# Wait carriers moved from per-engine registers to a small SBUF cell updated by engine instructions, in the projection, shift, edge and routing-norm phases

A Trainium2 kernel in raw Bass, reviewed for correctness before it was run.

## The reference

~~~python
import numpy as np
import jax
import jax.numpy as jnp
def _softmax(x, axis=-1):
    return jax.nn.softmax(x, axis=axis)
def _gelu(x):
    return jax.nn.gelu(x, approximate=True)
def _silu(x):
    return jax.nn.silu(x)
def _sigmoid(x):
    return jax.nn.sigmoid(x)
def _layernorm(x, axis=-1, eps=1e-05):
    m = jnp.mean(x, axis=axis, keepdims=True)
    v = jnp.var(x, axis=axis, keepdims=True)
    return (x - m) / jnp.sqrt(v + eps)
def _scatter_add(tgt, idx, src, axis=0):
    return tgt.at[idx].add(src)
def _segment_sum(src, seg, n):
    return jax.ops.segment_sum(src, seg, n)
kernel_name = 'mk_gnn_ffn_d1_gnn_r8_ce1056'
def setup_inputs(seed: int=0):
    np.random.seed(seed)
    _w = jnp.asarray
    def _rec_inputs():
        import jax
        import jax.numpy as jnp
        _gk = jax.random.key(seed)
        x = -0.0003713 + 1 * jax.random.normal(jax.random.fold_in(_gk, 1), (6250, 256), jnp.float32)
        src = jax.random.randint(jax.random.fold_in(_gk, 2), (200000,), 0, 6250, jnp.int32)
        dst = jax.random.randint(jax.random.fold_in(_gk, 3), (200000,), 0, 6250, jnp.int32)
        _o = jnp.argsort(dst, stable=True)
        src = src[_o]
        dst = dst[_o]
        return (x, src, dst)
    x, src, dst = _rec_inputs()
    def _L0_gnn_setup():
        import jax, jax.numpy as jnp
        import numpy as np
        N = 6250
        E = 100000
        IN = 256
        HID = 64
        HEADS = 4
        OUT = 256
        NEG_SLOPE = 0.2
        def _gat_layer(x, src, dst, W, a_src, a_dst, b, heads, concat):
            n = x.shape[0]
            h = (x @ W).reshape(n, heads, -1)
            al_s = jnp.einsum('nhf,hf->nh', h, a_src)
            al_d = jnp.einsum('nhf,hf->nh', h, a_dst)
            e = jax.nn.leaky_relu(al_s[src] + al_d[dst], NEG_SLOPE)
            m = jax.lax.stop_gradient(jax.ops.segment_max(e, dst, num_segments=n))
            ex = jnp.exp(e - m[dst])
            denom = jax.ops.segment_sum(ex, dst, num_segments=n)
            alpha = ex / (denom[dst] + 1e-16)
            out = jax.ops.segment_sum(h[src] * alpha[:, :, None], dst, num_segments=n)
            out = out.reshape(n, -1) if concat else out.mean(axis=1)
            return out + b
        key = jax.random.key(seed)
        ks = jax.random.split(key, 12)
        s = 0.1
        return {'x': jax.random.normal(ks[0], (N, IN), jnp.float32), 'edge_index': jax.random.randint(ks[1], (2, E), 0, N, dtype=jnp.int32), 'W1': jax.random.normal(ks[2], (IN, HEADS * HID), jnp.float32) * s, 'att_src1': jax.random.normal(ks[3], (HEADS, HID), jnp.float32) * s, 'att_dst1': jax.random.normal(ks[4], (HEADS, HID), jnp.float32) * s, 'b1': jnp.zeros((HEADS * HID,), jnp.float32), 'W2': jax.random.normal(ks[5], (HEADS * HID, OUT), jnp.float32) * s, 'att_src2': jax.random.normal(ks[6], (1, OUT), jnp.float32) * s, 'att_dst2': jax.random.normal(ks[7], (1, OUT), jnp.float32) * s, 'b2': jnp.zeros((OUT,), jnp.float32)}
    _L0_gnn_all = _L0_gnn_setup()
    _L0_gnn_in = {k: v for k, v in _L0_gnn_all.items() if k in ('W1', 'att_src1', 'att_dst1', 'b1', 'W2', 'att_src2', 'att_dst2', 'b2')}
    del _L0_gnn_all
    def _L0_ffn_setup():
        import jax, jax.numpy as jnp
        import numpy as np
        B, T, D, H, E = (16, 512, 256, 512, 8)
        key = jax.random.key(seed)
        ks = jax.random.split(key, 5)
        x = jax.random.normal(ks[0], (B, T, D), dtype=jnp.float32)
        gate_w = jax.random.normal(ks[1], (D, E), dtype=jnp.float32) * 0.02
        gate_b = jnp.zeros((E,), dtype=jnp.float32)
        W1 = jax.random.normal(ks[2], (E, D, H), dtype=jnp.float32) * 0.02
        b1 = jnp.zeros((E, H), dtype=jnp.float32)
        W2 = jax.random.normal(ks[3], (E, H, D), dtype=jnp.float32) * 0.02
        b2 = jnp.zeros((E, D), dtype=jnp.float32)
        return {'x': x, 'gate_w': gate_w, 'gate_b': gate_b, 'W1': W1, 'b1': b1, 'W2': W2, 'b2': b2}
    _L0_ffn_all = _L0_ffn_setup()
    _L0_ffn_in = {k: v for k, v in _L0_ffn_all.items() if k in ('gate_w', 'gate_b', 'W1', 'b1', 'W2', 'b2')}
    del _L0_ffn_all
    return {'x': x, 'src': src, 'dst': dst, 'L0_gnn_W1': _L0_gnn_in['W1'], 'L0_gnn_att_src1': _L0_gnn_in['att_src1'], 'L0_gnn_att_dst1': _L0_gnn_in['att_dst1'], 'L0_gnn_b1': _L0_gnn_in['b1'], 'L0_gnn_W2': _L0_gnn_in['W2'], 'L0_gnn_att_src2': _L0_gnn_in['att_src2'], 'L0_gnn_att_dst2': _L0_gnn_in['att_dst2'], 'L0_gnn_b2': _L0_gnn_in['b2'], 'L0_ffn_gate_w': _L0_ffn_in['gate_w'], 'L0_ffn_gate_b': _L0_ffn_in['gate_b'], 'L0_ffn_W1': _L0_ffn_in['W1'], 'L0_ffn_b1': _L0_ffn_in['b1'], 'L0_ffn_W2': _L0_ffn_in['W2'], 'L0_ffn_b2': _L0_ffn_in['b2']}
def reference(x, src, dst, L0_gnn_W1, L0_gnn_att_src1, L0_gnn_att_dst1, L0_gnn_b1, L0_gnn_W2, L0_gnn_att_src2, L0_gnn_att_dst2, L0_gnn_b2, L0_ffn_gate_w, L0_ffn_gate_b, L0_ffn_W1, L0_ffn_b1, L0_ffn_W2, L0_ffn_b2):
    import jax
    import jax.numpy as jnp
    def _L0_gnn_ref(x, edge_index, W1, att_src1, att_dst1, b1, W2, att_src2, att_dst2, b2):
        import jax, jax.numpy as jnp
        import numpy as np
        N = 6250
        E = 100000
        IN = 256
        HID = 64
        HEADS = 4
        OUT = 256
        NEG_SLOPE = 0.2
        def _gat_layer(x, src, dst, W, a_src, a_dst, b, heads, concat):
            n = x.shape[0]
            h = (x @ W).reshape(n, heads, -1)
            al_s = jnp.einsum('nhf,hf->nh', h, a_src)
            al_d = jnp.einsum('nhf,hf->nh', h, a_dst)
            e = jax.nn.leaky_relu(al_s[src] + al_d[dst], NEG_SLOPE)
            m = jax.lax.stop_gradient(jax.ops.segment_max(e, dst, num_segments=n))
            ex = jnp.exp(e - m[dst])
            denom = jax.ops.segment_sum(ex, dst, num_segments=n)
            alpha = ex / (denom[dst] + 1e-16)
            out = jax.ops.segment_sum(h[src] * alpha[:, :, None], dst, num_segments=n)
            out = out.reshape(n, -1) if concat else out.mean(axis=1)
            return out + b
        n = x.shape[0]
        loop = jnp.arange(n, dtype=edge_index.dtype)
        ei = jnp.concatenate([edge_index, jnp.stack([loop, loop])], axis=1)
        src, dst = (ei[0], ei[1])
        h = _gat_layer(x, src, dst, W1, att_src1, att_dst1, b1, HEADS, True)
        h = jax.nn.elu(h)
        out = _gat_layer(h, src, dst, W2, att_src2, att_dst2, b2, 1, False)
        return out
    def _L0_ffn_ref(x, gate_w, gate_b, W1, b1, W2, b2):
        import jax, jax.numpy as jnp
        import numpy as np
        B, T, D, H, E = (16, 512, 256, 512, 8)
        Bb, Tt, Dd = x.shape
        Ee = gate_w.shape[1]
        xf = x.reshape(-1, Dd)
        N = xf.shape[0]
        logits = xf @ gate_w + gate_b
        probs = jax.nn.softmax(logits, axis=-1)
        top2_vals, top2_idx = jax.lax.top_k(probs, 2)
        cw = jnp.zeros((N, Ee), dtype=xf.dtype).at[jnp.arange(N)[:, None], top2_idx].add(top2_vals)
        def step(acc, params):
            w1, bb1, w2, bb2, we = params
            h = jax.nn.gelu(xf @ w1 + bb1, approximate=False)
            y = h @ w2 + bb2
            return (acc + we[:, None] * y, None)
        out, _ = jax.lax.scan(step, jnp.zeros_like(xf), (W1, b1, W2, b2, cw.T))
        return out.reshape(Bb, Tt, Dd)
    edge_index = jnp.stack([src, dst])
    x = x + _L0_gnn_ref(_layernorm(x, axis=-1), edge_index, L0_gnn_W1, L0_gnn_att_src1, L0_gnn_att_dst1, L0_gnn_b1, L0_gnn_W2, L0_gnn_att_src2, L0_gnn_att_dst2, L0_gnn_b2)
    x = x + _L0_ffn_ref(_layernorm(x, axis=-1)[None], L0_ffn_gate_w, L0_ffn_gate_b, L0_ffn_W1, L0_ffn_b1, L0_ffn_W2, L0_ffn_b2)[0]
    return x
_drawn_inputs = setup_inputs
def setup_inputs(seed=0):
    import zlib
    import numpy as np
    out = dict(_drawn_inputs(seed))
    spreads = {'L0_gnn_b1': (0.0, 0.1),
     'L0_gnn_b2': (0.0, 0.1),
     'L0_ffn_gate_b': (0.0, 0.463),
     'L0_ffn_b1': (0.0, 0.8),
     'L0_ffn_b2': (0.0, 0.329)}
    factors = {'L0_ffn_W1': 3.02, 'L0_ffn_W2': 2.853}
    for name, (base, spread) in spreads.items():
        noise = np.random.default_rng([zlib.crc32(name.encode()), seed]).standard_normal(out[name].shape)
        drawn = base * np.exp(spread * noise) if base else spread * noise
        out[name] = jnp.asarray(drawn.astype(out[name].dtype))
    for name, factor in factors.items():
        out[name] = (out[name] * factor).astype(out[name].dtype)
    return out
~~~

## The kernel before

This version passed the check below.

Parts that the change does not touch are left out, as marked.

~~~python
import concourse.bass as bass
from concourse import mybir
from contextlib import ExitStack
F32 = mybir.dt.float32
I32 = mybir.dt.int32
U32 = mybir.dt.uint32
ALU = mybir.AluOpType
ACT = mybir.ActivationFunctionType
AX = mybir.AxisListType
RMAX = bass.bass_isa.ReduceOp.max
P = 128
N = 6250
E = 200000
D = 256
HEADS = 4
HID = 512
EXPERTS = 8
NT = -(-N // P)
LAST = N - (NT - 1) * P
W = 256
G = W // P
WINDOWS = -(-E // W)
WROWS = -(-WINDOWS // 16) * 16
STEP_ITEMS = 4
ST = STEP_ITEMS * G
STEPS = -(-(WINDOWS + NT - 1) // (2 * STEP_ITEMS)) * 2
ITEMS = STEPS * STEP_ITEMS
BLOCKS = -(-ITEMS // P)
NOWHERE = 8191
SLOPE = 0.2
SAFE_SPREAD = 16.0
BIG = 1.0e30
SLOT_TILES = (2 * N + EXPERTS * (P - 1)) // P
SLOT_TILES += SLOT_TILES % 2
SLOTS = SLOT_TILES * P
class Done:
    def __init__(self, eng, sem, base=0):
        self.eng, self.sem, self.base, self.n = eng, sem, base, 0
    def then_wait(self, instruction, carrier=None):
        self.n += 1
        instruction.then_inc(self.sem, 1)
        self.eng.wait_ge(self.sem, self.base + self.n)
        if carrier is not None:
            carrier.after_waits()
class Carrier:
    def __init__(self, eng, name):
        reg = eng.alloc_register(name)
        eng.reg_mov(reg, 0)
        self.eng, self.reg = eng, reg
    def after_waits(self):
        self.eng.reg_add(self.reg, self.reg, 1)
def steps(eng, count, body, ways=2):
    for step in range(ways):
        body(step, step, 0)
    tail = count - ways - count % ways
    with eng.Fori(1, tail // ways) as turn:
        for way in range(ways):
            body(turn * ways + way, way, turn)
    for step in range(tail, count):
        body(step, step % ways, step // ways)
def number(step):
    return isinstance(step, int)
def early(step):
    return number(step) and step < 2
def build(nc, x, src, dst, w1, a_src1, a_dst1, b1, w2, a_src2, a_dst2, b2,
          gate_w, gate_b, fw1, fb1, fw2, fb2, out):
    with ExitStack() as ctx:
        keep = Buffers(nc, ctx)
        k = keep.sb
        keep.ident = k("ident", [P, P], F32)
        keep.ones = k("ones", [P, P], F32)
        keep.col = k("col", [P, P], F32)
        keep.bank = [ctx.enter_context(nc.psum_tensor(f"bank{n}", [P, 512], F32)) for n in range(8)]
        keep.acc = k("acc", [P, NT + 1, D + HEADS], F32)
        dram = lambda name, shape, dt: nc.dram_tensor(name, shape, dt, kind="Internal").ap()
        keep.src_win = dram("src_windows", [WROWS, W], I32)
        keep.dst_win = dram("dst_windows", [WROWS, W], I32)
        keep.tile_row = dram("tile_row", [BLOCKS, P], I32)
        keep.table = [dram("table1", [NT * P, D + HEADS], F32), dram("table2", [NT * P, D + 1], F32)]
        keep.mid = dram("mid_x", [NT * P, D], F32)
        keep.sent = dram("sent", [SLOTS, D], F32)
        keep.back = dram("back", [SLOTS, D], F32)
        keep.expert_row = dram("expert_row", [1, P], I32)
        with ExitStack() as edge_ctx:
            eb = keep.within(edge_ctx)
            eb.src_idx = eb.sb("src_idx", [P, ITEMS, G], I32)
            eb.dst_loc = eb.sb("dst_loc", [P, ITEMS, G], F32)
            eb.tile_of = eb.sb("tile_of", [1, BLOCKS * P], I32)
            eb.sd = eb.sb("sd", [P, NT, 2 * HEADS], F32)
            eb.du = eb.sb("du", [P, NT + 1, 2 * HEADS], F32)
            eb.wx = eb.sb("wx", [P, 2, D + 2 * HEADS], F32)
            eb.seg = eb.sb("seg", [P, NT + 1, HEADS], F32)
            plan_phase(nc, keep, eb, src, dst)
            weights_phase(nc, keep, eb, 1, w1, a_src1, a_dst1, HEADS)
            project_phase(nc, keep, eb, 1, HEADS, x, None)
            shift_phase(nc, keep, eb, 1, HEADS)
            edge_phase(nc, keep, eb, 1, HEADS)
            weights_phase(nc, keep, eb, 2, w2, a_src2, a_dst2, 1)
            project_phase(nc, keep, eb, 2, 1, None, b1)
            shift_phase(nc, keep, eb, 2, 1)
            edge_phase(nc, keep, eb, 2, 1, clear=keep.sent)
        keep.clear_semaphores()
        with ExitStack() as ffn_ctx:
            fb = keep.within(ffn_ctx)
            fb.w1 = fb.sb("fw1", [P, EXPERTS, 2, HID], F32)
            fb.w2 = fb.sb("fw2", [P, EXPERTS, HID // P, D], F32)
            fb.b1 = fb.sb("fb1", [P, EXPERTS, HID], F32)
            fb.b2 = fb.sb("fb2", [P, EXPERTS, D], F32)
# ... lines 109 to 117 left out
class Buffers:
    def __init__(self, nc, ctx, sems=None):
        self.nc, self.ctx = nc, ctx
        self.sems = [] if sems is None else sems
    def within(self, ctx):
        return Buffers(self.nc, ctx, self.sems)
    def sb(self, name, shape, dt):
        return self.ctx.enter_context(self.nc.sbuf_tensor(name, shape, dt))
    def sem(self, name):
        self.sems.append(self.nc.alloc_semaphore(name=name))
# ... lines 128 to 132 left out
def plan_phase(nc, kp, eb, src, dst):
    main = E // W
    rest = E - main * W
    with ExitStack() as ctx:
# ... lines 137 to 174 left out
        with nc.Block() as block:
            @block.gpsimd
            def _(pool):
                done = Done(pool, pool_done)
                done.then_wait(nc.gpsimd.memset(kp.ident[:, :], 0.0))
                nc.gpsimd.affine_select(out=kp.ident[:, :], in_=kp.ident[:, :], compare_op=ALU.not_equal, fill=1.0,
                                        base=0, pattern=[[-1, P]], channel_multiplier=1).then_inc(const_done, 1)
                nc.gpsimd.iota(kp.col[:, :], [[1, P]], base=0, channel_multiplier=0,
                               allow_small_or_imprecise_dtypes=True).then_inc(const_done, 1)
                nc.gpsimd.iota(low[:, :], [[P, NT + 1]], base=0, channel_multiplier=0,
                               allow_small_or_imprecise_dtypes=True).then_inc(const_done, 1)
                nc.gpsimd.iota(item[:, :], [[P, BLOCKS]], base=0, channel_multiplier=1,
                               allow_small_or_imprecise_dtypes=True).then_inc(const_done, 1)
                pool.wait_ge(win_ready, 1)
                for blk in range(BLOCKS):
                    if blk >= 2:
                        pool.wait_ge(val_ready, 2 * (blk - 1))
                    for n, table in enumerate((kp.src_win, kp.dst_win)):
                        pool.indirect_dma_start(raw[:, blk % 2, n, :], None, table,
                                                bass.IndirectOffsetOnAxis(win_i[:, blk:blk + 1], 0)).then_inc(
                                                    raw_in[blk % 2], 16)
            @block.sync
            def _(sp):
                sp.dma_start(kp.src_win[0:main, :], src[0:main * W].rearrange("(a b) -> a b", b=W)).then_inc(
                    windows_written, 16)
                sp.dma_start(kp.dst_win[0:main, :], dst[0:main * W].rearrange("(a b) -> a b", b=W)).then_inc(
                    windows_written, 16)
                sp.dma_start(kp.src_win[main:main + 1, 0:rest], src[main * W:E].rearrange("(a b) -> a b", a=1)
                             ).then_inc(windows_written, 16)
                sp.dma_start(kp.dst_win[main:main + 1, 0:rest], dst[main * W:E].rearrange("(a b) -> a b", a=1)
                             ).then_inc(windows_written, 16)
                sp.wait_ge(pads_ready, 2)
                for table, pad in ((kp.src_win, pad_src), (kp.dst_win, pad_dst)):
                    sp.dma_start(table[main:main + 1, rest:W], pad[0:1, 0:W - rest]).then_inc(windows_written, 16)
                    sp.dma_start(table[main + 1:WROWS, :].rearrange("a b -> (a b)").rearrange("(o n) -> o n", o=1),
                                 pad[0:1, W - rest:]).then_inc(windows_written, 16)
                sp.wait_ge(windows_written, 8 * 16)
                sp.dma_start(first[:, :], kp.dst_win.rearrange("(p a) b -> p (a b)", a=7)).then_inc(first_in, 16)
                sp.wait_ge(win_ready, 1)
                for blk in range(BLOCKS):
                    sp.dma_start(kp.tile_row[blk:blk + 1, :].rearrange("o p -> p o"), tile_i[:, blk:blk + 1]
                                 ).then_inc(tile_written, 16)
                sp.wait_ge(tile_written, 16 * BLOCKS)
                sp.dma_start(eb.tile_of[:, :], kp.tile_row.rearrange("a p -> (a p)").rearrange("(o n) -> o n", o=1)
                             ).then_inc(tile_written, 16)
                sp.wait_ge(tile_written, 16 * (BLOCKS + 1))
            @block.vector
            def _(dve):
                done = Done(dve, dve_done)
                nc.vector.memset(pad_src[:, :], 0).then_inc(pads_ready, 1)
                nc.vector.memset(pad_dst[:, :], NOWHERE).then_inc(pads_ready, 1)
                nc.vector.memset(zero[:, :], 0.0)
                nc.vector.memset(eb.du[:, NT, :], 0.0)
                nc.vector.memset(kp.acc[:, NT, :], 0.0)
                done.then_wait(nc.vector.memset(kp.ones[:, :], 1.0))
                dve.wait_ge(first_in, 16)
                dve.wait_ge(const_done, 4)
                done.then_wait(nc.vector.tensor_copy(firstf[:, :], first[:, ::W]))
                done.then_wait(nc.vector.tensor_tensor(
                    below[:, :, :], firstf[:, :].unsqueeze(1).to_broadcast([rows, NT + 1, 7]),
                    low[0:rows, :].unsqueeze(2).to_broadcast([rows, NT + 1, 7]), ALU.is_lt))
                nc.vector.tensor_reduce(count[:, :], below[:, :, :], AX.X, ALU.add).then_inc(count_ready, 1)
                dve.wait_ge(c_ready, 1)
                done.then_wait(nc.vector.tensor_copy(c[:, :], kp.bank[0][:, 0:NT + 1]))
                done.then_wait(nc.vector.tensor_scalar(start[:, :], c[:, 0:NT], -1.0, 0.0, ALU.add, ALU.max))
                done.then_wait(nc.vector.tensor_tensor(length[:, :], c[:, 1:NT + 1], start[:, :], ALU.subtract))
                done.then_wait(nc.vector.tensor_tensor_scan(end[:, :], length[:, :], zero[:, :], 0.0, ALU.add, ALU.add))
                done.then_wait(nc.vector.tensor_tensor(off[:, :], c[:, 1:NT + 1], end[:, :], ALU.subtract))
                item_b = item[:, :].unsqueeze(2).to_broadcast([P, BLOCKS, NT])
                done.then_wait(nc.vector.tensor_tensor(
                    cmp[:, :, :], end[:, :].unsqueeze(1).to_broadcast([P, BLOCKS, NT]), item_b, ALU.is_le))
                done.then_wait(nc.vector.tensor_reduce(tile_f[:, :], cmp[:, :, :], AX.X, ALU.add))
                done.then_wait(nc.vector.tensor_copy(tile_i[:, :], tile_f[:, :]))
                done.then_wait(nc.vector.tensor_single_scalar(low_of[:, :], tile_f[:, :], float(P), ALU.mult))
                done.then_wait(nc.vector.tensor_tensor(
                    cmp[:, :, :], low_of[:, :].unsqueeze(2).to_broadcast([P, BLOCKS, NT]),
                    low[:, 0:NT].unsqueeze(1).to_broadcast([P, BLOCKS, NT]), ALU.is_equal))
                done.then_wait(nc.vector.tensor_tensor(
                    cmp[:, :, :], cmp[:, :, :], off[:, :].unsqueeze(1).to_broadcast([P, BLOCKS, NT]), ALU.mult))
                done.then_wait(nc.vector.tensor_reduce(win_f[:, :], cmp[:, :, :], AX.X, ALU.add))
                done.then_wait(nc.vector.tensor_tensor(win_f[:, :], win_f[:, :], item[:, :], ALU.add))
                done.then_wait(nc.vector.tensor_single_scalar(win_f[:, :], win_f[:, :], float(WROWS - 1), ALU.min))
                nc.vector.tensor_copy(win_i[:, :], win_f[:, :]).then_inc(win_ready, 1)
                for blk in range(BLOCKS):
                    dve.wait_ge(raw_in[blk % 2], 32 * (blk // 2 + 1))
                    if blk >= 2:
                        dve.wait_ge(turned, blk - 1)
                    nc.vector.tensor_copy(val[:, blk % 2, 0, :], raw[:, blk % 2, 0, :]).then_inc(val_ready, 1)
                    nc.vector.tensor_scalar(val[:, blk % 2, 1, :], raw[:, blk % 2, 1, :], low_of[:, blk:blk + 1],
# ... lines 264 to 342 left out
def project_phase(nc, kp, eb, layer, heads, x, bias):
    table = kp.table[layer - 1]
    R = D + heads
    C = D + 2 * heads
    OWN = 3 if layer == 1 else 5
    with ExitStack() as ctx:
# ... lines 349 to 364 left out
        exp_ready = b.sem(f"exp_ready_{layer}")
        turned = b.sem(f"y_turned_{layer}")
        yt_ready = b.sem(f"yt_ready_{layer}")
        product = b.sem(f"product_{layer}")
        kept = b.sem(f"h_kept_{layer}")
        copied = b.sem(f"sd_copied_{layer}")
        table_out = b.sem(f"table_out_{layer}")
        bias_in = b.sem(f"bias_in_{layer}")
        turn = [kp.bank[0], kp.bank[1]]
        prod = [kp.bank[2], kp.bank[3]]
        with nc.Block() as block:
            @block.sync
            def _(sp):
                if bias is not None:
                    sp.dma_start(bias_b[:, :], bias.unsqueeze(0).to_broadcast([P, D])).then_inc(bias_in, 16)
                def load(t, j, pair):
                    if not early(t):
                        sp.wait_ge(y_ready, t - 1)
                    few = LAST if number(t) and t == NT - 1 else P
                    if few < P:
                        sp.dma_start(xt[0:few, j, :], x[t * P:t * P + few, :]).then_inc(x_in[j], 16)
                    else:
                        sp.dma_start(xt[:, j, :], x[bass.ds(t * P, P), :]).then_inc(x_in[j], 16)
                if layer == 1:
                    sp.wait_ge(xt_zeroed, 1)
                    steps(sp, NT, load)
            @block.gpsimd
            def _(pool):
                def store(t, j, pair):
                    pool.wait_ge(kept, t + 1)
                    pool.dma_start(table[bass.ds(t * P, P), :], kp.acc[:, t, 0:R]).then_inc(table_out, 16)
                steps(pool, NT, store)
                pool.wait_ge(table_out, 16 * NT)
            @block.vector
            def _(dve):
                done = Done(dve, dve_done)
                met = Carrier(dve, f"dve_waits_{layer}")
                def norm(t, j, pair):
                    done.base, done.n = t * OWN, 0
                    dve.wait_ge(x_in[j], (pair + 1) * 16)
                    done.then_wait(nc.vector.bn_stats(st[:, :], xt[:, j, :]), carrier=met)
                    done.then_wait(nc.vector.bn_aggr(mv[:, :], st[:, :]))
                    nc.vector.tensor_single_scalar(rs[:, 0:1], mv[:, 1:2], 1e-5, ALU.add).then_inc(var_ready, 1)
                    dve.wait_ge(std_ready, t + 1)
                    done.then_wait(nc.vector.reciprocal(rs[:, 1:2], rs[:, 1:2]))
                    if not early(t):
                        dve.wait_ge(turned, t - 1)
                    last = nc.vector.tensor_scalar(y[:, j, :], xt[:, j, :], mv[:, 0:1], rs[:, 1:2],
                                                   ALU.subtract, ALU.mult)
                    last.then_inc(y_ready, 1)
                def finish(t, j, pair):
                    done.base, done.n = t * OWN, 0
                    a = kp.acc[:, t, 0:D].rearrange("p (h f) -> p h f", h=HEADS)
                    o = xt[:, j, :]
                    done.then_wait(nc.vector.tensor_scalar(rs[:, :], kp.acc[:, t, D:D + HEADS], 1e-16, None, ALU.add))
                    done.then_wait(nc.vector.reciprocal(rs[:, :], rs[:, :]))
                    done.then_wait(nc.vector.tensor_tensor(
                        o.rearrange("p (h f) -> p h f", h=HEADS), a,
                        rs[:, :].unsqueeze(2).to_broadcast([P, HEADS, D // HEADS]), ALU.mult))
                    done.then_wait(nc.vector.tensor_tensor(o, o, bias_b[:, :], ALU.add))
                    nc.vector.tensor_single_scalar(neg[:, j, :], o, 0.0, ALU.min).then_inc(neg_ready, 1)
                    done.then_wait(nc.vector.tensor_single_scalar(o, o, 0.0, ALU.max))
                    dve.wait_ge(exp_ready, t + 1)
                    if not early(t):
                        dve.wait_ge(turned, t - 1)
                    nc.vector.scalar_tensor_tensor(y[:, j, :], neg[:, j, :], -1.0, o, ALU.add, ALU.add
                                                   ).then_inc(y_ready, 1)
                def keep(t, j, pair):
                    dve.wait_ge(product, t + 1)
                    nc.vector.tensor_single_scalar(kp.acc[:, t, 0:R], prod[j][:, 0:R], 1.0, ALU.mult).then_inc(kept, 1)
                    nc.vector.tensor_copy(eb.sd[:, t, 0:2 * heads], prod[j][:, D:C]).then_inc(copied, 1)
                make = norm if layer == 1 else finish
                if layer == 1:
# ... lines 438 to 496 left out
def shift_phase(nc, kp, eb, layer, heads):
    H = heads
    R = D + H
    with ExitStack() as ctx:
        b = kp.within(ctx)
        ends = b.sb(f"ends_{layer}", [P, 2 * HEADS], F32)
        all_ends = b.sb(f"all_ends_{layer}", [P, 2 * HEADS], F32)
        spread = b.sb(f"spread_{layer}", [P, HEADS], F32)
        wide_f = b.sb(f"wide_f_{layer}", [P, 1], F32)
        wide = b.sb(f"wide_{layer}", [P, 1], I32)
        idx = b.sb(f"slow_idx_{layer}", [P, G], I32)
        row = b.sb(f"slow_row_{layer}", [P, G, R], F32)
        pen = b.sb(f"slow_pen_{layer}", [P, G, P], F32)
        cand = b.sb(f"slow_cand_{layer}", [P, G, H, P], F32)
        best = b.sb(f"slow_best_{layer}", [P, G * H], F32)
        z = b.sb(f"z_{layer}", [P, NT, HEADS], F32)
        ws = b.sb(f"ws_{layer}", [P, NT, HEADS], F32)
        dve_done = b.sem(f"shift_dve_done_{layer}")
        slow_done = b.sem(f"slow_dve_done_{layer}")
        ends_ready = b.sem(f"ends_ready_{layer}")
        all_ready = b.sem(f"all_ends_ready_{layer}")
        wide_ready = b.sem(f"wide_ready_{layer}")
        idx_ready = b.sem(f"slow_idx_ready_{layer}")
        row_in = b.sem(f"slow_row_in_{layer}")
        cand_ready = b.sem(f"slow_cand_ready_{layer}")
        turned = b.sem(f"slow_turned_{layer}")
        taken = b.sem(f"slow_taken_{layer}")
        arg_ready = b.sem(f"self_arg_ready_{layer}")
        ws_ready = b.sem(f"self_weight_ready_{layer}")
        s_all = eb.sd[:, :, 0:H]
        d_all = eb.sd[:, :, H:2 * H]
        with nc.Block() as block:
            @block.gpsimd
            def _(pool):
                pool.wait_ge(ends_ready, 1)
                nc.gpsimd.partition_all_reduce(all_ends[:, 0:2 * H], ends[:, 0:2 * H], P, RMAX
                                               ).then_inc(all_ready, 1)
                pool.wait_ge(wide_ready, 1)
                is_wide = pool.value_load(wide[0:1, 0:1], min_val=0, max_val=1)
                met = Carrier(pool, f"pool_waits_slow_{layer}")
                with pool.If(is_wide > 0):
                    with pool.Fori(0, ITEMS) as i:
                        pool.wait_ge(idx_ready, i + 1)
                        met.after_waits()
                        for g in range(G):
                            pool.indirect_dma_start(row[:, g, :], None, kp.table[layer - 1],
                                                    bass.IndirectOffsetOnAxis(idx[:, g:g + 1], 0)).then_inc(row_in, 16)
            @block.scalar
            def _(act):
                act.wait_ge(wide_ready, 1)
                is_wide = act.value_load(wide[0:1, 0:1], min_val=0, max_val=1)
                with act.If(is_wide > 0):
                    with act.Fori(0, ITEMS) as i:
                        act.wait_ge(taken, i)
                        nc.scalar.copy(idx[:, :], eb.src_idx[:, i, :]).then_inc(idx_ready, 1)
                act.wait_ge(arg_ready, 1)
                nc.scalar.activation(ws[:, :, 0:H], z[:, :, 0:H], ACT.Exp).then_inc(ws_ready, 1)
            @block.tensor
            def _(pe):
                pe.wait_ge(wide_ready, 1)
                is_wide = pe.value_load(wide[0:1, 0:1], min_val=0, max_val=1)
                with pe.If(is_wide > 0):
                    with pe.Fori(0, ITEMS) as i:
                        pe.wait_ge(cand_ready, i + 1)
                        for g in range(G):
                            for h in range(H):
                                last = nc.tensor.transpose(kp.bank[g][:, h * P:(h + 1) * P], cand[:, g, h, :],
                                                           kp.ident[:, :])
                        last.then_inc(turned, 1)
            @block.vector
            def _(dve):
                done = Done(dve, dve_done)
                nc.vector.tensor_reduce(ends[:, 0:H], s_all.rearrange("p t h -> p h t"), AX.X, ALU.max)
                done.then_wait(nc.vector.tensor_reduce(ends[:, H:2 * H], s_all.rearrange("p t h -> p h t"), AX.X,
                                                       ALU.min))
                nc.vector.tensor_single_scalar(ends[:, H:2 * H], ends[:, H:2 * H], -1.0, ALU.mult
# ... lines 573 to 628 left out
def edge_phase(nc, kp, eb, layer, heads, clear=None):
    H = heads
    R = D + H
    table = kp.table[layer - 1]
    SETS = 4
    with ExitStack() as ctx:
        b = kp.within(ctx)
        idx = b.sb(f"idx_{layer}", [P, SETS, ST], I32)
        rows = b.sb(f"rows_{layer}", [P, SETS, ST, D + HEADS], F32)
        hit = b.sb(f"hit_{layer}", [P, 2, ST, P], F32)
        hit_t = b.sb(f"hit_t_{layer}", [P, 2, ST, P], F32)
        arg = b.sb(f"arg_{layer}", [P, 2, ST, H], F32)
        idx_ready = b.sem(f"idx_ready_{layer}")
        rows_in = [b.sem(f"rows_in{j}_{layer}") for j in range(SETS)]
        hit_ready = b.sem(f"hit_ready_{layer}")
        turned = b.sem(f"hit_turned_{layer}")
        hit_t_ready = b.sem(f"hit_t_ready_{layer}")
        spread = b.sem(f"du_spread_{layer}")
        arg_done = b.sem(f"arg_dve_done_{layer}")
        arg_ready = b.sem(f"arg_ready_{layer}")
        weight_ready = b.sem(f"weight_ready_{layer}")
        scaled = b.sem(f"rows_scaled_{layer}")
        summed = b.sem(f"rows_summed_{layer}")
        added = b.sem(f"sums_added_{layer}")
        turn_bank = kp.bank[0:2]
        du_bank = kp.bank[2:4]
        sum_bank = kp.bank[4:8]
        zeros = b.sb(f"zeros_{layer}", [P, D], F32)
        zeros_ready = b.sem(f"zeros_ready_{layer}")
        sent_zeroed = b.sem(f"sent_zeroed_{layer}")
        with nc.Block() as block:
            if clear is not None:
                @block.sync
                def _(sp):
                    sp.wait_ge(zeros_ready, 1)
                    sp.dma_start(clear.rearrange("(n p) d -> p n d", p=P),
                                 zeros[:, :].unsqueeze(1).to_broadcast([P, SLOT_TILES, D])).then_inc(sent_zeroed, 16)
                    sp.wait_ge(sent_zeroed, 16)
            @block.gpsimd
            def _(pool):
                met = Carrier(pool, f"pool_waits_{layer}")
                def gather(s, way, turn):
                    pool.wait_ge(idx_ready, s + 1)
                    if not number(s) or s >= SETS:
                        pool.wait_ge(summed, s - SETS + 1)
                    met.after_waits()
                    for n in range(ST):
                        pool.indirect_dma_start(rows[:, way, n, 0:R], None, table,
                                                bass.IndirectOffsetOnAxis(idx[:, way, n:n + 1], 0)).then_inc(
                                                    rows_in[way], 16)
                steps(pool, STEPS, gather, SETS)
            @block.scalar
            def _(act):
                def stage(s, way, turn):
                    if not number(s) or s >= SETS:
                        act.wait_ge(rows_in[way], turn * (16 * ST))
                    nc.scalar.copy(idx[:, way, :], eb.src_idx[:, bass.ds(s * STEP_ITEMS, STEP_ITEMS), :]
                                   ).then_inc(idx_ready, 1)
                def copy_hit(s, par):
                    act.wait_ge(turned, s + 1)
                    if not early(s):
                        act.wait_ge(spread, s - 1)
                    for m in range(2):
                        half = slice(m * (ST // 2), (m + 1) * (ST // 2))
                        nc.scalar.copy(hit_t[:, par, half, :], turn_bank[m][:, :].rearrange("p (n e) -> p n e", e=P)
                                       ).then_inc(hit_t_ready, 1)
                def weigh(s, way, turn):
                    act.wait_ge(arg_ready, s + 1)
                    nc.scalar.activation(rows[:, way, :, D:D + H], arg[:, way % 2, :, :], ACT.Exp
                                         ).then_inc(weight_ready, 1)
                def step(s, way, turn):
                    if not number(s) or s + 2 < STEPS:
                        stage(s + 2, (way + 2) % SETS, turn + (way + 2) // SETS)
                    if not number(s) or s + 1 < STEPS:
                        copy_hit(s + 1, (way + 1) % 2)
                    weigh(s, way, turn)
                stage(0, 0, 0)
# ... lines 706 to 795 left out
def route_norm_phase(nc, kp, fb, x, b2, gate_w, fw1, fw2, fb1, fb2):
    OWN = 6
    with ExitStack() as ctx:
# ... lines 799 to 812 left out
        mid_out = [b.sem(f"mid_out{j}") for j in range(2)]
        var_ready = b.sem("mid_var_ready")
        std_ready = b.sem("mid_std_ready")
        y_ready = b.sem("mid_y_ready")
        y_kept = b.sem("mid_y_kept")
        turned = b.sem("mid_turned")
        yt_ready = b.sem("mid_yt_ready")
        product = b.sem("gate_product")
        kept = b.sem("logits_kept")
        with nc.Block() as block:
            @block.sync
            def _(sp):
                sp.dma_start(bias_b[:, :], b2.unsqueeze(0).to_broadcast([P, D])).then_inc(small_in, 16)
                with nc.allow_non_contiguous_dma(reason="gate weights, 8 columns"):
                    sp.dma_start(gate[:, :, :], gate_w.rearrange("(c p) e -> p c e", p=P)).then_inc(small_in, 16)
                sp.wait_ge(zeroed, 1)
                def load(t, j, pair):
                    if not early(t):
                        sp.wait_ge(mid_out[j], pair * 16)
                        sp.wait_ge(y_ready, t - 1)
                    if number(t) and t == NT - 1:
                        sp.dma_start(xt[0:LAST, j, :], x[t * P:N, :]).then_inc(x_in[j], 16)
                    else:
                        sp.dma_start(xt[:, j, :], x[bass.ds(t * P, P), :]).then_inc(x_in[j], 16)
                steps(sp, NT, load)
            @block.gpsimd
            def _(pool):
                def store(t, j, pair):
                    pool.wait_ge(mid_ready, t + 1)
                    pool.dma_start(kp.mid[bass.ds(t * P, P), :], xt[:, j, :]).then_inc(mid_out[j], 16)
                steps(pool, NT, store)
                for j in range(2):
                    pool.wait_ge(mid_out[j], 16 * ((NT + 1 - j) // 2))
            @block.vector
            def _(dve):
                done = Done(dve, dve_done)
                met = Carrier(dve, "dve_waits_mid")
                def make(t, j, pair):
                    done.base, done.n = t * OWN, 0
                    o = xt[:, j, :]
                    done.then_wait(nc.vector.tensor_scalar(rs[:, 0:1], kp.acc[:, t, D:D + 1], 1e-16, None, ALU.add))
                    done.then_wait(nc.vector.reciprocal(rs[:, 0:1], rs[:, 0:1]))
                    dve.wait_ge(x_in[j], (pair + 1) * 16)
                    if not early(t):
                        dve.wait_ge(y_kept, t - 1)
                        dve.wait_ge(turned, t - 1)
                    done.then_wait(nc.vector.scalar_tensor_tensor(y[:, j, :], kp.acc[:, t, 0:D], rs[:, 0:1],
                                                                  bias_b[:, :], ALU.mult, ALU.add))
                    nc.vector.tensor_tensor(o, o, y[:, j, :], ALU.add).then_inc(mid_ready, 1)
                    dve.wait_ge(mid_ready, t + 1)
                    done.then_wait(nc.vector.bn_stats(st[:, :], o), carrier=met)
                    done.then_wait(nc.vector.bn_aggr(mv[:, :], st[:, :]))
                    nc.vector.tensor_single_scalar(rs[:, 1:2], mv[:, 1:2], 1e-5, ALU.add).then_inc(var_ready, 1)
                    dve.wait_ge(std_ready, t + 1)
                    done.then_wait(nc.vector.reciprocal(rs[:, 2:3], rs[:, 2:3]))
                    nc.vector.tensor_scalar(y[:, j, :], o, mv[:, 0:1], rs[:, 2:3], ALU.subtract, ALU.mult
                                            ).then_inc(y_ready, 1)
                def keep(t, j):
                    dve.wait_ge(product, t + 1)
                    nc.vector.tensor_single_scalar(fb.logits[:, t, :], kp.bank[2 + j][:, 0:EXPERTS], 1.0, ALU.mult
                                                   ).then_inc(kept, 1)
                nc.vector.memset(xt[:, :, :], 0.0).then_inc(zeroed, 1)
                dve.wait_ge(small_in, 32)
                make(0, 0, 0)
                make(1, 1, 0)
                keep(0, 0)
                with dve.Fori(1, NT // 2) as pair:
                    make(pair * 2, 0, pair)
                    keep(pair * 2 - 1, 1)
                    make(pair * 2 + 1, 1, pair)
                    keep(pair * 2, 0)
                make(NT - 1, 0, NT // 2)
                keep(NT - 2, 1)
# ... lines 886 to 935 left out
def route_phase(nc, kp, fb, gate_b):
    X = EXPERTS
    with ExitStack() as ctx:
# ... lines 939 to 967 left out
        with nc.Block() as block:
            @block.sync
            def _(sp):
                sp.dma_start(gb[:, :], gate_b.unsqueeze(0).to_broadcast([P, X])).then_inc(gb_in, 16)
            @block.gpsimd
            def _(pool):
                nc.gpsimd.iota(down[:, :], [[-1, X]], base=X, channel_multiplier=0,
                               allow_small_or_imprecise_dtypes=True).then_inc(const_done, 1)
                nc.gpsimd.iota(node[:, :], [[0, 1]], base=0, channel_multiplier=1,
                               allow_small_or_imprecise_dtypes=True).then_inc(const_done, 1)
                nc.gpsimd.affine_select(out=lower[:, :], in_=kp.ones[:, :], compare_op=ALU.is_gt, fill=0.0,
                                        base=0, pattern=[[1, P]], channel_multiplier=-1).then_inc(const_done, 1)
                pool.wait_ge(slots_ready, 1)
# ... lines 981 to 1053 left out
def expert_phase(nc, kp, fb):
    HC = HID // P
    with ExitStack() as ctx:
# ... lines 1057 to 1073 left out
        T = SLOT_TILES
        with nc.Block() as block:
            @block.sync
            def _(sp):
# ... lines 1078 to 1081 left out
                steps(sp, T, load)
            @block.gpsimd
            def _(pool):
                def store(k, j, pair):
# ... lines 1086 to 1192 left out
def combine_phase(nc, kp, fb, out):
    with ExitStack() as ctx:
        b = kp.within(ctx)
        SETS = 4
# ... lines 1197 to 1205 left out
        with nc.Block() as block:
            @block.gpsimd
            def _(pool):
                for t in range(NT):
# ... lines 1210 to 1246 left out
_INS = ['x', 'src', 'dst', 'L0_gnn_W1', 'L0_gnn_att_src1', 'L0_gnn_att_dst1', 'L0_gnn_b1', 'L0_gnn_W2',
        'L0_gnn_att_src2', 'L0_gnn_att_dst2', 'L0_gnn_b2', 'L0_ffn_gate_w', 'L0_ffn_gate_b', 'L0_ffn_W1',
        'L0_ffn_b1', 'L0_ffn_W2', 'L0_ffn_b2']
def kernel(**inputs):
# ... lines 1251 to 1256 left out
    for name in _INS:
        a = _np.ascontiguousarray(inputs[name])
        arrays[f"in_{name}"] = a
        args.append(nc.dram_tensor(f"in_{name}", a.shape, _mybir.dt.from_np(a.dtype), kind="ExternalInput").ap())
    args.append(nc.dram_tensor("out_0", (N, D), _mybir.dt.float32, kind="ExternalOutput").ap())
# ... lines 1262 to 1265 left out
~~~

## The change

Some waits in the dynamic loops need an instruction of their own after them, so that the following `bn_aggr` or indirect DMA does not have to hold them. This version drops the register that each `Carrier` allocated and uses a tiny elementwise add on an SBUF cell instead. The cell is zeroed once in the plan phase. The Vector engine uses column 0 and GpSimd column 1, so the two engines never share bytes and the value stays zero.

~~~diff
--- before.py
+++ after.py
@@ -42,14 +42,12 @@
         self.eng.wait_ge(self.sem, self.base + self.n)
         if carrier is not None:
             carrier.after_waits()
 class Carrier:
-    def __init__(self, eng, name):
-        reg = eng.alloc_register(name)
-        eng.reg_mov(reg, 0)
-        self.eng, self.reg = eng, reg
+    def __init__(self, engine, cell):
+        self.engine, self.cell = engine, cell
     def after_waits(self):
-        self.eng.reg_add(self.reg, self.reg, 1)
+        self.engine.tensor_tensor(self.cell, self.cell, self.cell, ALU.add)
 def steps(eng, count, body, ways=2):
     for step in range(ways):
         body(step, step, 0)
     tail = count - ways - count % ways
@@ -68,8 +66,9 @@
         keep = Buffers(nc, ctx)
         k = keep.sb
         keep.ident = k("ident", [P, P], F32)
         keep.ones = k("ones", [P, P], F32)
+        keep.cell = k("cell", [P, 2], F32)
         keep.col = k("col", [P, P], F32)
         keep.bank = [ctx.enter_context(nc.psum_tensor(f"bank{n}", [P, 512], F32)) for n in range(8)]
         keep.acc = k("acc", [P, NT + 1, D + HEADS], F32)
         dram = lambda name, shape, dt: nc.dram_tensor(name, shape, dt, kind="Internal").ap()
@@ -223,8 +222,9 @@
                 done = Done(dve, dve_done)
                 nc.vector.memset(pad_src[:, :], 0).then_inc(pads_ready, 1)
                 nc.vector.memset(pad_dst[:, :], NOWHERE).then_inc(pads_ready, 1)
                 nc.vector.memset(zero[:, :], 0.0)
+                nc.vector.memset(kp.cell[:, :], 0.0)
                 nc.vector.memset(eb.du[:, NT, :], 0.0)
                 nc.vector.memset(kp.acc[:, NT, :], 0.0)
                 done.then_wait(nc.vector.memset(kp.ones[:, :], 1.0))
                 dve.wait_ge(first_in, 16)
@@ -397,9 +397,9 @@
                 pool.wait_ge(table_out, 16 * NT)
             @block.vector
             def _(dve):
                 done = Done(dve, dve_done)
-                met = Carrier(dve, f"dve_waits_{layer}")
+                met = Carrier(nc.vector, kp.cell[:, 0:1])
                 def norm(t, j, pair):
                     done.base, done.n = t * OWN, 0
                     dve.wait_ge(x_in[j], (pair + 1) * 16)
                     done.then_wait(nc.vector.bn_stats(st[:, :], xt[:, j, :]), carrier=met)
@@ -532,9 +532,9 @@
                 nc.gpsimd.partition_all_reduce(all_ends[:, 0:2 * H], ends[:, 0:2 * H], P, RMAX
                                                ).then_inc(all_ready, 1)
                 pool.wait_ge(wide_ready, 1)
                 is_wide = pool.value_load(wide[0:1, 0:1], min_val=0, max_val=1)
-                met = Carrier(pool, f"pool_waits_slow_{layer}")
+                met = Carrier(nc.gpsimd, kp.cell[:, 1:2])
                 with pool.If(is_wide > 0):
                     with pool.Fori(0, ITEMS) as i:
                         pool.wait_ge(idx_ready, i + 1)
                         met.after_waits()
@@ -665,9 +665,9 @@
                                  zeros[:, :].unsqueeze(1).to_broadcast([P, SLOT_TILES, D])).then_inc(sent_zeroed, 16)
                     sp.wait_ge(sent_zeroed, 16)
             @block.gpsimd
             def _(pool):
-                met = Carrier(pool, f"pool_waits_{layer}")
+                met = Carrier(nc.gpsimd, kp.cell[:, 1:2])
                 def gather(s, way, turn):
                     pool.wait_ge(idx_ready, s + 1)
                     if not number(s) or s >= SETS:
                         pool.wait_ge(summed, s - SETS + 1)
@@ -845,9 +845,9 @@
                     pool.wait_ge(mid_out[j], 16 * ((NT + 1 - j) // 2))
             @block.vector
             def _(dve):
                 done = Done(dve, dve_done)
-                met = Carrier(dve, "dve_waits_mid")
+                met = Carrier(nc.vector, kp.cell[:, 0:1])
                 def make(t, j, pair):
                     done.base, done.n = t * OWN, 0
                     o = xt[:, j, :]
                     done.then_wait(nc.vector.tensor_scalar(rs[:, 0:1], kp.acc[:, t, D:D + 1], 1e-16, None, ALU.add))
~~~

## The check

The check is the build for the chip, then a run in the instruction-level simulator with its race detector on. The run must end, and the outputs must be finite and agree with the reference within bounds. The ways it can end:

A. it passes
B. a data race: two accesses to the same memory (SBUF, PSUM or DRAM) that nothing orders, a PSUM bank conflict among them
C. a semaphore race: a wait that different increments can meet, or an increment or clear that is not ordered with a wait and can change what the wait sees
D. deadlock or hang: instructions wait on each other for ever, whether the build finds the cycle, the simulator stops, or the run times out
E. NaN or inf turns up in an output or on the way
F. wrong values: finite, but they differ from the reference by more than the check allows
G. a read of memory that was never written or still holds another tile's data, or an access out of bounds
H. the build refuses the kernel: no space, an operand or instruction that the hardware rules do not allow, or a check of the builder such as low-precision accumulation
I. the chip stops the program with an error

## The review, before the run

The register add touched no memory. The new carrier, `self.engine.tensor_tensor(self.cell, self.cell, self.cell, ALU.add)`, both reads and writes SBUF. Each carrier therefore depends on the previous one on the same cell, and the carrier itself increments no semaphore.

**Initialisation: safe.** `nc.vector.memset(kp.cell[:, :], 0.0)` comes before `done.then_wait(nc.vector.memset(kp.ones[:, :], 1.0))` on the same engine. `zero` already relies on that wait in the same way before `tensor_tensor_scan` reads it. All users of the cell are in later blocks.

**Vector against GpSimd: safe.** Columns 0:1 and 1:2 are disjoint bytes. Vector carriers run in `project_phase` and `route_norm_phase`, and GpSimd carriers in `shift_phase` and `edge_phase`, so they never share a block.

**Vector carriers: safe.** In `norm` and `make` the carrier follows the wait on `bn_stats`. It is followed by `done.then_wait(nc.vector.bn_aggr(mv[:, :], st[:, :]))`. Waiting for that later Vector instruction also covers the carrier, so tile t+1's carrier is ordered after tile t's. `bn_aggr` still comes after the `bn_stats` wait in program order.

**Semaphore counts: unchanged.** The carrier has no `then_inc`, and `OWN` and `done.n` count as before. `idx_ready`, `summed` and `rows_in` are untouched, so no new deadlock or semaphore race appears.

**Shapes, space and numerics: safe.** The cell is [128, 2] fp32, 8 bytes per partition. The argument order matches the other `tensor_tensor` calls. Both inputs start at partition 0, and no PSUM is involved. The sum 0 + 0 stays 0 and nothing else reads it, so outputs cannot change.

**GpSimd carriers in `edge_phase`: not closed.** Here `ST` = 4 × 2 = 8. `gather` runs two waits, one carrier and eight indirect DMAs per step. The DMAs increment `rows_in[way]` when their data lands, which does not report completion of the carrier. No GpSimd compute instruction with a semaphore lies between two carriers.

The first trips show this with numbers. `gather(0)` waits for `idx_ready` 1 and `gather(1)` waits for 2. ScalarE's `stage` makes those increments, and for s < `SETS` (4) it does not wait on `rows_in`. `gather` skips `summed` for s < 4 as well. Carrier 1 may therefore start without any wait that depends on carrier 0, yet it reads and rewrites the same 128 words of `kp.cell[:, 1:2]`.

From s = 4 on, `pool.wait_ge(summed, s - SETS + 1)` is tied to step s-4's gathered rows. It says nothing about carrier s-1. The hazard repeats on all 208 steps and in both layers.

The kernel's own style points the same way. On GpSimd, `done.then_wait(nc.gpsimd.memset(kp.ident[:, :], 0.0))` guards the in-place `affine_select`. On Vector, every visible read after write is waited for; only a write after a read goes unguarded, as with `neg` and then `o` in `finish`.

The Trainium skill, in "GPSIMD Engine Reference", says that completion of a Pool instruction gates what waits on its semaphore and does not hold back the next Pool instruction. It names stale data only where another core's partitions are read. Here each core re-reads its own 16 partitions, so the chip would probably give the right value. The open point is whether the race detector makes that per-core exception or demands a wait for any same-engine read after write.

**GpSimd carrier in `shift_phase`.** It has the same weakness inside `pool.Fori(0, ITEMS)`, but only if `is_wide > 0`. There `row_in`, `cand_ready` and `taken` likewise stem from the DMAs and not from the carrier.

The least trusted place is `met.after_waits()` in `gather`: an in-place update on GpSimd with no increment and no wait for the previous update. If it fails, it is reported as a race on the cell in layer 1's edge phase, with no wrong value.

A 0.34, B 0.56, C 0.01, D 0.02, E 0.01, F 0.01, G 0.01, H 0.03, I 0.01.

Forecast: B.

## The result

The version failed with a data race.

~~~text
RaceCondition: Single-core race (core 0)
READ(cell) without proper synchronization with prior op WRITE(cell) which is Pool instruction #77, but this READ is only synchronized with Pool instructions through #75.
Prior Instruction I-951 :  PL TensorTensor wait:S[idx_ready_1]>=1 out=[dt.float32@cell_set+1:[[2, 128], [1, 1]]] in=[dt.float32@cell_set+1:[[2, 128], [1, 1]], dt.float32@cell_set+1:[[2, 128], [1, 1]]] op=AluOpType.add 
Current Instruction I-977 :  PL TensorTensor wait:S[idx_ready_1]>=2 out=[dt.float32@cell_set+1:[[2, 128], [1, 1]]] in=[dt.float32@cell_set+1:[[2, 128], [1, 1]], dt.float32@cell_set+1:[[2, 128], [1, 1]]] op=AluOpType.add 
~~~

## The repair

A later version passed the same check. Against the failing version:

~~~diff
--- before.py
+++ after.py
@@ -30,29 +30,31 @@
 SLOPE = 0.2
 SAFE_SPREAD = 16.0
 BIG = 1.0e30
 SLOT_TILES = (2 * N + EXPERTS * (P - 1)) // P
 SLOT_TILES += SLOT_TILES % 2
 SLOTS = SLOT_TILES * P
 class Done:
     def __init__(self, eng, sem, base=0):
         self.eng, self.sem, self.base, self.n = eng, sem, base, 0
-    def then_wait(self, instruction, carrier=None):
+    def then_wait(self, instruction, carrier=None, before=0):
         self.n += 1
         instruction.then_inc(self.sem, 1)
         self.eng.wait_ge(self.sem, self.base + self.n)
         if carrier is not None:
-            carrier.after_waits()
+            carrier.after_waits(before)
 class Carrier:
-    def __init__(self, engine, cell):
-        self.engine, self.cell = engine, cell
-    def after_waits(self):
-        self.engine.tensor_tensor(self.cell, self.cell, self.cell, ALU.add)
+    def __init__(self, eng, vector_or_gpsimd, cell, sem):
+        self.eng, self.ops, self.cell, self.sem = eng, vector_or_gpsimd, cell, sem
+    def after_waits(self, before):
+        if not number(before) or before > 0:
+            self.eng.wait_ge(self.sem, before)
+        self.ops.tensor_tensor(self.cell[:, 1:2], self.cell[:, 0:1], self.cell[:, 0:1], ALU.add).then_inc(self.sem, 1)
 def steps(eng, count, body, ways=2):
     for step in range(ways):
         body(step, step, 0)
     tail = count - ways - count % ways
     with eng.Fori(1, tail // ways) as turn:
         for way in range(ways):
             body(turn * ways + way, way, turn)
     for step in range(tail, count):
         body(step, step % ways, step // ways)
@@ -61,19 +63,19 @@
 def early(step):
     return number(step) and step < 2
 def build(nc, x, src, dst, w1, a_src1, a_dst1, b1, w2, a_src2, a_dst2, b2,
           gate_w, gate_b, fw1, fb1, fw2, fb2, out):
     with ExitStack() as ctx:
         keep = Buffers(nc, ctx)
         k = keep.sb
         keep.ident = k("ident", [P, P], F32)
         keep.ones = k("ones", [P, P], F32)
-        keep.cell = k("cell", [P, 2], F32)
+        keep.cell = k("cell", [P, 4], F32)
         keep.col = k("col", [P, P], F32)
         keep.bank = [ctx.enter_context(nc.psum_tensor(f"bank{n}", [P, 512], F32)) for n in range(8)]
         keep.acc = k("acc", [P, NT + 1, D + HEADS], F32)
         dram = lambda name, shape, dt: nc.dram_tensor(name, shape, dt, kind="Internal").ap()
         keep.src_win = dram("src_windows", [WROWS, W], I32)
         keep.dst_win = dram("dst_windows", [WROWS, W], I32)
         keep.tile_row = dram("tile_row", [BLOCKS, P], I32)
         keep.table = [dram("table1", [NT * P, D + HEADS], F32), dram("table2", [NT * P, D + 1], F32)]
         keep.mid = dram("mid_x", [NT * P, D], F32)
@@ -392,23 +394,23 @@
             def _(pool):
                 def store(t, j, pair):
                     pool.wait_ge(kept, t + 1)
                     pool.dma_start(table[bass.ds(t * P, P), :], kp.acc[:, t, 0:R]).then_inc(table_out, 16)
                 steps(pool, NT, store)
                 pool.wait_ge(table_out, 16 * NT)
             @block.vector
             def _(dve):
                 done = Done(dve, dve_done)
-                met = Carrier(nc.vector, kp.cell[:, 0:1])
+                met = Carrier(dve, nc.vector, kp.cell[:, 0:2], b.sem(f"norm_waits_met_{layer}"))
                 def norm(t, j, pair):
                     done.base, done.n = t * OWN, 0
                     dve.wait_ge(x_in[j], (pair + 1) * 16)
-                    done.then_wait(nc.vector.bn_stats(st[:, :], xt[:, j, :]), carrier=met)
+                    done.then_wait(nc.vector.bn_stats(st[:, :], xt[:, j, :]), carrier=met, before=t)
                     done.then_wait(nc.vector.bn_aggr(mv[:, :], st[:, :]))
                     nc.vector.tensor_single_scalar(rs[:, 0:1], mv[:, 1:2], 1e-5, ALU.add).then_inc(var_ready, 1)
                     dve.wait_ge(std_ready, t + 1)
                     done.then_wait(nc.vector.reciprocal(rs[:, 1:2], rs[:, 1:2]))
                     if not early(t):
                         dve.wait_ge(turned, t - 1)
                     last = nc.vector.tensor_scalar(y[:, j, :], xt[:, j, :], mv[:, 0:1], rs[:, 1:2],
                                                    ALU.subtract, ALU.mult)
                     last.then_inc(y_ready, 1)
@@ -527,23 +529,23 @@
         d_all = eb.sd[:, :, H:2 * H]
         with nc.Block() as block:
             @block.gpsimd
             def _(pool):
                 pool.wait_ge(ends_ready, 1)
                 nc.gpsimd.partition_all_reduce(all_ends[:, 0:2 * H], ends[:, 0:2 * H], P, RMAX
                                                ).then_inc(all_ready, 1)
                 pool.wait_ge(wide_ready, 1)
                 is_wide = pool.value_load(wide[0:1, 0:1], min_val=0, max_val=1)
-                met = Carrier(nc.gpsimd, kp.cell[:, 1:2])
+                met = Carrier(pool, nc.gpsimd, kp.cell[:, 2:4], b.sem(f"slow_waits_met_{layer}"))
                 with pool.If(is_wide > 0):
                     with pool.Fori(0, ITEMS) as i:
                         pool.wait_ge(idx_ready, i + 1)
-                        met.after_waits()
+                        met.after_waits(i)
                         for g in range(G):
                             pool.indirect_dma_start(row[:, g, :], None, kp.table[layer - 1],
                                                     bass.IndirectOffsetOnAxis(idx[:, g:g + 1], 0)).then_inc(row_in, 16)
             @block.scalar
             def _(act):
                 act.wait_ge(wide_ready, 1)
                 is_wide = act.value_load(wide[0:1, 0:1], min_val=0, max_val=1)
                 with act.If(is_wide > 0):
                     with act.Fori(0, ITEMS) as i:
@@ -660,24 +662,24 @@
             if clear is not None:
                 @block.sync
                 def _(sp):
                     sp.wait_ge(zeros_ready, 1)
                     sp.dma_start(clear.rearrange("(n p) d -> p n d", p=P),
                                  zeros[:, :].unsqueeze(1).to_broadcast([P, SLOT_TILES, D])).then_inc(sent_zeroed, 16)
                     sp.wait_ge(sent_zeroed, 16)
             @block.gpsimd
             def _(pool):
-                met = Carrier(nc.gpsimd, kp.cell[:, 1:2])
+                met = Carrier(pool, nc.gpsimd, kp.cell[:, 2:4], b.sem(f"gather_waits_met_{layer}"))
                 def gather(s, way, turn):
                     pool.wait_ge(idx_ready, s + 1)
                     if not number(s) or s >= SETS:
                         pool.wait_ge(summed, s - SETS + 1)
-                    met.after_waits()
+                    met.after_waits(s)
                     for n in range(ST):
                         pool.indirect_dma_start(rows[:, way, n, 0:R], None, table,
                                                 bass.IndirectOffsetOnAxis(idx[:, way, n:n + 1], 0)).then_inc(
                                                     rows_in[way], 16)
                 steps(pool, STEPS, gather, SETS)
             @block.scalar
             def _(act):
                 def stage(s, way, turn):
                     if not number(s) or s >= SETS:
@@ -840,33 +842,33 @@
                 def store(t, j, pair):
                     pool.wait_ge(mid_ready, t + 1)
                     pool.dma_start(kp.mid[bass.ds(t * P, P), :], xt[:, j, :]).then_inc(mid_out[j], 16)
                 steps(pool, NT, store)
                 for j in range(2):
                     pool.wait_ge(mid_out[j], 16 * ((NT + 1 - j) // 2))
             @block.vector
             def _(dve):
                 done = Done(dve, dve_done)
-                met = Carrier(nc.vector, kp.cell[:, 0:1])
+                met = Carrier(dve, nc.vector, kp.cell[:, 0:2], b.sem("mid_waits_met"))
                 def make(t, j, pair):
                     done.base, done.n = t * OWN, 0
                     o = xt[:, j, :]
                     done.then_wait(nc.vector.tensor_scalar(rs[:, 0:1], kp.acc[:, t, D:D + 1], 1e-16, None, ALU.add))
                     done.then_wait(nc.vector.reciprocal(rs[:, 0:1], rs[:, 0:1]))
                     dve.wait_ge(x_in[j], (pair + 1) * 16)
                     if not early(t):
                         dve.wait_ge(y_kept, t - 1)
                         dve.wait_ge(turned, t - 1)
                     done.then_wait(nc.vector.scalar_tensor_tensor(y[:, j, :], kp.acc[:, t, 0:D], rs[:, 0:1],
                                                                   bias_b[:, :], ALU.mult, ALU.add))
                     nc.vector.tensor_tensor(o, o, y[:, j, :], ALU.add).then_inc(mid_ready, 1)
                     dve.wait_ge(mid_ready, t + 1)
-                    done.then_wait(nc.vector.bn_stats(st[:, :], o), carrier=met)
+                    done.then_wait(nc.vector.bn_stats(st[:, :], o), carrier=met, before=t)
                     done.then_wait(nc.vector.bn_aggr(mv[:, :], st[:, :]))
                     nc.vector.tensor_single_scalar(rs[:, 1:2], mv[:, 1:2], 1e-5, ALU.add).then_inc(var_ready, 1)
                     dve.wait_ge(std_ready, t + 1)
                     done.then_wait(nc.vector.reciprocal(rs[:, 2:3], rs[:, 2:3]))
                     nc.vector.tensor_scalar(y[:, j, :], o, mv[:, 0:1], rs[:, 2:3], ALU.subtract, ALU.mult
                                             ).then_inc(y_ready, 1)
                 def keep(t, j):
                     dve.wait_ge(product, t + 1)
                     nc.vector.tensor_single_scalar(fb.logits[:, t, :], kp.bank[2 + j][:, 0:EXPERTS], 1.0, ALU.mult
~~~

## Which parts matter

Each of these was run through the same check:

- only the part of the repair at lines 39 to 39 (from `def then_wait(self, instruction, carrier=None):`) of the failing version: failed with a data race, as before
- only the part of the repair at lines 536 to 540 (from `met = Carrier(nc.gpsimd, kp.cell[:, 1:2])`) of the failing version: was refused by the build ("IndexError: slice (Some(2), Some(4), None) for dimension 1 is out of range [0, 2] for [128, 2] /   line 1262, in kernel: build(nc, *args) /   line 95, in build: shift_phase(nc, keep, eb, 1, HEADS)")
- only the part of the repair at lines 669 to 674 (from `met = Carrier(nc.gpsimd, kp.cell[:, 1:2])`) of the failing version: was refused by the build ("IndexError: slice (Some(2), Some(4), None) for dimension 1 is out of range [0, 2] for [128, 2] /   line 1262, in kernel: build(nc, *args) /   line 96, in build: edge_phase(nc, keep, eb, 1, HEADS)")

## Why

**The fault.** The failing version turned the carrier into an instruction that touches memory: `self.engine.tensor_tensor(self.cell, self.cell, self.cell, ALU.add)`. It reads and writes the same word of SBUF in every partition, and it has no `then_inc`. Each carrier therefore reads what the previous carrier on that engine wrote. The register add that it replaced accessed no SBUF.

**How the message arises.** In `edge_phase`, `gather(s)` waits for `idx_ready` at `s + 1`, so the instruction with `wait:S[idx_ready_1]>=1` is the carrier of step 0 in layer 1. The one with `wait:S[idx_ready_1]>=2` is the carrier of step 1.

Between them stand `ST` = 8 indirect DMAs, whose `then_inc` on `rows_in[way]` reports landed data and not the carrier. `SETS` is 4, so neither step waits on `summed`. ScalarE raises `idx_ready` for these steps without any wait that depends on a Pool carrier. The second carrier thus starts with no wait that shows the first one complete. The tool says this in counts: the write is Pool instruction #77, and the read is synchronized only through #75. What instruction #75 is cannot be read from the printed text.

**What the repair does.** Two lines of `Carrier.after_waits` put the carriers in order. The add now ends in `.then_inc(self.sem, 1)`, and `self.eng.wait_ge(self.sem, before)` precedes it. At step s the wait asks for s increments, exactly the carriers of steps 0 to s-1. Over 208 steps the last wait asks for 207. This is a real completion order, so it is a cure and not a silencing of the check.

For `gather` it also needs `met.after_waits(s)` and the constructor call that supplies a semaphore.

The repair also stops working in place: it reads `self.cell[:, 0:1]` and writes `self.cell[:, 1:2]`. That removes the read after write reported by the tool, while two carriers still write the same word. Whether that separation alone would pass is not run. Widening the cell to `[P, 4]` only serves the separate source and destination columns.

**The runs of parts.** Adding only the `before` parameter to `then_wait` failed with a data race as before, since nothing uses it yet. The `shift_phase` part and the `edge_phase` part alone were each refused because `2:4` lies outside a cell of width 2. Those refusals show that the parts depend on the widening. They do not show which of them is needed against the race.

**What stays open.** The waits added to the Vector carriers look unnecessary against the race. `bn_aggr` follows the carrier on the same engine and is waited for, and the layer 1 projection precedes the reported edge phase in the code. No run takes the rest of the repair without them, so this is not tested. The `shift_phase` carrier likewise has no increment of its own, but it runs only inside `pool.If(is_wide > 0)`, and nothing printed shows that branch being taken.

A smaller repair that the code suggests keeps the in-place cell of width 2 and gives the GpSimd carriers a semaphore, with a wait for the previous one (not run).

## On a chip

The outputs would very probably not change: the cell is zeroed behind a wait, every carrier writes 0 + 0, and no other code reads it, so even a stale read gives zero; this rests on the code. The Trainium skill's "GPSIMD Engine Reference" says consecutive Pool instructions are no barrier between cores and reports stale bytes where another core wrote the partitions; here each core re-reads its own 16 partitions, a case for which the page reports no measurement.

## The review in hindsight

The review was right in letter and place. The deciding step was to ask what the semaphores between two carriers report: "The DMAs increment `rows_in[way]` when their data lands, which does not report completion of the carrier." It then counted steps 0 and 1, where `summed` is skipped, and that is the pair the tool printed.

It left 0.34 on a pass because it could not tell whether the detector exempts one core's own partitions. The run shows no such exemption for this pair. A small slip is "The hazard repeats on all 208 steps": step 0 of each layer has no earlier carrier in its phase.

Its closing of the Vector carriers through the waited `bn_aggr` fits the report, which names only Pool, but no run isolates it.

## What to carry to other kernels

When a register operation is replaced by an engine instruction on memory, list its reads and writes and look for a dependency on its own previous trip. A scratch cell that always holds zero still counts as memory: this run reported an in-place add that re-read it without a wait for the add that had written it.

On GpSimd, do not take a DMA's completion increment as proof that the compute instruction issued before it has completed. Give that instruction its own increment, and wait for the previous trip's count before it runs again.
